# A change to a kernel

A Trainium2 kernel in raw Bass. Each change is traced through the code before it is run; then its result is given, and at the end why.

## The inputs

The reference program's inputs, by name, type and shape:

~~~text
L0_attn_X: float32 [8, 512, 128]
L0_attn_W_in: float32 [128, 4096]
L0_attn_b_in: float32 [4096]
L0_attn_W_out: float32 [1024, 128]
L0_attn_b_out: float32 [128]
L0_ffn_W1: float32 [8, 128, 512]
L0_ffn_b1: float32 [8, 512]
L0_ffn_W2: float32 [8, 512, 128]
L0_ffn_b2: float32 [8, 128]
L0_ffn_Wr: float32 [128, 8]
L0_ffn_br: float32 [8]
L1_attn_W_q: float32 [128, 128]
L1_attn_b_q: float32 [128]
L1_attn_W_k: float32 [128, 128]
L1_attn_b_k: float32 [128]
L1_attn_W_v: float32 [128, 128]
L1_attn_b_v: float32 [128]
L1_attn_W_o: float32 [128, 128]
L1_attn_b_o: float32 [128]
L1_ffn_w_router: float32 [128]
L1_ffn_w_block: float32 [128, 128]
~~~

## The kernel

This version passes the check below. Parts that the changes do not touch are left out, as marked.

~~~python
from contextlib import ExitStack
import numpy as np
import concourse.bass as bass
from concourse import mybir
ALU = mybir.AluOpType
ACT = mybir.ActivationFunctionType
AX = mybir.AxisListType
F32 = mybir.dt.float32
F32R = mybir.dt.float32r
P = 128
B, T, D = 8, 512, 128
NC = T // P
H0, E0 = 16, 64
PAIRS = H0 // 2
QUADS = H0 // 4
ATT_EPS = 1e-4
LN_EPS = 1e-5
NE, FF = 8, 512
NF = FF // P
# ... lines 20 to 23 left out
NQ = B * QUADS
HR = 6
def build(nc, a, out):
# ... lines 27 to 31 left out
    rwd = scratch("routing", (2, NE, T))
    with ExitStack() as ctx:
        def both(name, shape):
            return ctx.enter_context(nc.sbuf_tensor(name, shape, F32))
        ident = both("ident", [P, P])
        b1, b2 = both("b1", [P, NE * NF]), both("b2", [P, NE])
        wr, br, etri = both("wr", [P, NE]), both("br", [P, NE]), both("etri", [P, NE, NE])
        stats_f, mv_f = both("stats_f", [P, NC, 6]), both("mv_f", [P, NC, 2])
        std_f, rstd_f = both("std_f", [P, NC]), both("rstd_f", [P, NC])
        lg, pr = both("lg", [P, NC, NE]), both("pr", [P, NC, NE])
        m4, i4 = both("m4", [P, NC]), both("i4", [P, NC])
        gt, eq = both("gt", [P, NC, NE, NE]), both("eq", [P, NC, NE, NE])
        rank, rw = both("rank", [P, NC, NE]), both("rw", [P, NC, NE])
        holder = both("holder2", [P, 1])
        front = holder, b1, b2, wr, br, etri, stats_f, mv_f, std_f, rstd_f, lg, pr, m4, i4, gt, eq, rank, rw
        first = build_attention(nc, ctx, a, ident, x1, dsum, drec)
        build_rest(nc, ctx, a, ident, front, x1, rwd, out, first)
def product(nc, out, lhsT, rhs, start=True, stop=True):
# ... lines 50 to 55 stand in the diff
            return own.enter_context(nc.sbuf_tensor(name, shape, dt))
        def psum(name, shape):
            return own.enter_context(nc.psum_tensor(name, shape, F32))
        def sem(name):
            return ctx.enter_context(nc.semaphore(name))
        wqkg = [sb("wqkg_h", [P, PAIRS, 3, P], F32R), sb("wqkg_l", [P, PAIRS, 3, P], F32R)]
        wv = [sb("wv_h", [P, H0 * E0], F32R), sb("wv_l", [P, H0 * E0], F32R)]
        bv = sb("bv", [P, H0 * E0])
        xs = [sb("xh", [P, 2, T], F32R), sb("xl", [P, 2, T], F32R)]
        xa = sb("xa", [P, NC, D])
        query = sb("query", [P, 3, T])
        key = sb("key", [P, 3, T])
        sqq = sb("sqq", [P, 2, T])
# ... lines 69 to 85 left out
        wout = sb("wout", [P, PAIRS, D])
        bqkg = sb("bqkg", [P, PAIRS, 3])
        bout = sb("bout", [P, 1])
        ones = sb("ones", [P, 32])
        gT = sb("gT", [P, PAIRS, T])
        hT = sb("hT", [P, 2, 2, T])
        vt = sb("vt", [P, NC, H0 * E0])
        wsum = sb("wsum", [P, 4, T])
        srow = sb("srow", [P, T])
        ssum = sb("ssum", [P, 4 * T // P])
        srec = sb("srec", [P, 4 * T // P])
        oT = sb("oT", [P, T])
        xc = sb("xc", [P, NC, D])
        sc = psum("sc", [P, 2, 2, T])
        pj = psum("pj", [P, 3, T])
        av = psum("av", [P, T])
        s_w_in = sem("s_w_in")
# ... lines 103 to 109 stand in the diff
        s_xa = sem("s_xa")
        s_stats = sem("s_stats")
        s_mv = sem("s_mv")
        s_std = sem("s_std")
        s_rstd = sem("s_rstd")
        s_xn = sem("s_xn")
        s_xs = sem("s_xs")
        s_pj = sem("s_pj")
        s_pj_free = sem("s_pj_free")
        s_sq = sem("s_sq")
        s_row = sem("s_row")
        s_high = sem("s_high")
        s_sc = sem("s_sc")
        s_d2 = sem("s_d2")
        s_sqrt = sem("s_sqrt")
        s_ln = sem("s_ln")
        s_w = sem("s_w")
        s_added = sem("s_added")
        s_av = sem("s_av")
        s_gated = sem("s_gated")
        s_sum_out = sem("s_sum_out")
        s_sum_in = sem("s_sum_in")
        s_rec = sem("s_rec")
        s_rec_out = sem("s_rec_out")
        s_bc = sem("s_bc")
# ... lines 135 to 141 stand in the diff
        def bank_uses(j, k):
            names = []
            b, q = divmod(j, QUADS)
            if j + 1 < NQ:
                names += [("p", j + 1, i) for i in (((Q0, K0), (Q1, K1), (G0,), (G1,))[k])]
            if k == 0 and 0 <= j - 2 < NQ:
                names.append(("sum", j - 2))
            if k == 1 and q == 1 and b < B:
                names += [("v", b, n) for n in range(4, 8)]
            if k == 1 and 0 <= j - 3 < NQ:
                names.append(("out", j - 3))
            if k == 2 and q == 2 and b >= 1:
                names.append(("out_t", b - 1))
            if k == 2 and q == 2 and b + 1 < B:
                names += [("turn", b + 1, h) for h in range(2)]
            if k == 2 and j + 1 < NQ:
                names += [("q2", j + 1), ("k2", j + 1)]
            if k == 3 and q == 0 and b < B:
                names += [("v", b, n) for n in range(4)]
            return names
        use = {("turn", 0, 0): 0, ("turn", 0, 1): 1}
        for j in PERIODS:
            for k in range(SLOTS):
                for name in bank_uses(j, k):
                    use[name] = len(use)
        def weights_to_split():
            n, first = PAIRS * 3 * P, PAIRS * 3 * P // QUADS
# ... lines 169 to 176 stand in the diff
                sp.dma_start(tile[:, :, :], X[b]).then_inc(sem, 16)
            load_x(xa, 0, s_xa)
            sp.dma_start(ident[:, :], a["c_ident"]).then_inc(s_ident, 16)
            n = PAIRS * 3 * P
            staged = w[:, 1].rearrange("p u c t -> p (u c t)")
# ... lines 182 to 192 stand in the diff
            def normalizer(j):
                q = j % QUADS
                sp.wait_ge(s_pj_free, use["sum", j] + 1)
                sp.dma_start(dsum[q], srow[0:P:32, :]).then_inc(s_sum_out, 16)
                sp.wait_ge(s_sum_out, 16 * (j + 1))
                sp.dma_start(ssum[:, :], dsum[q].rearrange("u t -> (u t)").rearrange("(p k) -> p k", p=P)).then_inc(s_sum_in, 16)
                sp.wait_ge(s_rec, j + 1)
                sp.dma_start(drec[q].rearrange("r v t -> (r v t)").rearrange("(p k) -> p k", p=P), srec[:, :]).then_inc(s_rec_out, 16)
                sp.wait_ge(s_rec_out, 16 * (j + 1))
                for v in range(2):
                    sp.dma_start(hT[64 * v:64 * v + 64, j % 2, :, :],
                                 drec[q, :, v, :].partition_broadcast(64)).then_inc(s_bc, 16)
            def store_x1(b):
                sp.wait_ge(s_pj_free, use["out_t", b] + 1)
                sp.dma_start(x1[b], xc[:, :, :]).then_inc(s_x1_out, 16)
                sp.wait_ge(s_x1_out, 16 * (b + 1))
            for j in range(NQ - 3):
                normalizer(j)
                b, q = divmod(j, QUADS)
                if q == 0 and b >= 1:
                    store_x1(b - 1)
                    load_x(xc, b, s_xc)
                if q == 2 and b + 2 < B:
                    sp.wait_ge(s_pj, use["turn", b + 1, 1] + 1)
                    load_x(xa, b + 2, s_xa)
            return normalizer, store_x1
        def gpsimd(pool):
            nc.gpsimd.memset(ones[:, :], 1.0).then_inc(s_ones, 1)
            nc.gpsimd.memset(head[:, :, :], 0.0).then_inc(s_ones, 1)
# ... lines 222 to 227 stand in the diff
                if j >= 1:
                    pool.wait_ge(s_pj, use["q2", j - 1] + 1)
                nc.gpsimd.tensor_tensor(sqq[:, r, :], query[:, g % 3, :], query[:, g % 3, :], ALU.mult).then_inc(s_sq, 1)
                pool.wait_ge(s_pj_free, use["p", j, 3 * r + 1] + 1)
                if j >= 1:
                    pool.wait_ge(s_pj, use["k2", j - 1] + 1)
                nc.gpsimd.tensor_tensor(sqk[:, r, :], key[:, g % 3, :], key[:, g % 3, :], ALU.mult).then_inc(s_sq, 1)
            def add_chunks(j, u):
                n = 3 * (4 * j + u)
                pool.wait_ge(s_w, 4 * j + u + 1)
                if j >= 1:
                    pool.wait_ge(s_pj, use["sum", j - 1] + 1)
                nc.gpsimd.tensor_tensor(wsum[:, u, :], w[:, j % 2, u, 0, :], w[:, j % 2, u, 1, :], ALU.add).then_inc(s_added, 1)
# ... lines 241 to 249 left out
            for j in range(-1, NQ):
# ... lines 251 to 255 left out
                if j == -1:
                    for k, (source, hi, lo) in enumerate(weights_to_split()[1:]):
                        pool.wait_ge(s_rest_h, k + 1)
                        nc.gpsimd.tensor_tensor(lo, source, hi.bitcast(F32), ALU.subtract).then_inc(s_rest_l, 1)
# ... lines 260 to 263 left out
        def tensor(pe):
            def bank(name):
                n = use[name]
# ... lines 267 to 269 left out
            def turn(b):
                pe.wait_ge(s_xn, NC * (b + 1))
                for h in range(2):
                    n = bank(("turn", b, h))
                    for c in range(2 * h, 2 * h + 2):
                        m = nc.tensor.transpose(pj[:, n, c % 2 * P:(c % 2 + 1) * P], xa[:, c, :], ident[:, :])
                    m.then_inc(s_pj, 1)
            def values(b, n):
                c, h = divmod(n, 2)
                if n == 0 and b == 0:
                    pe.wait_ge(s_rest_l, 2)
                product(nc, pj[:, bank(("v", b, n)), :], [x[:, b % 2, c * P:(c + 1) * P] for x in xs],
                        [v[:, h * T:(h + 1) * T] for v in wv]).then_inc(s_pj, 1)
            def projection(j, i):
# ... lines 284 to 291 stand in the diff
                n = bank((name, j))
                pe.wait_ge(s_sq, 4 * j + 4)
                for u in range(4):
                    m = nc.tensor.matmul(pj[32 * u:32 * u + 32, n, :], head[:, u // 2, :], squares[:, u % 2, :],
                                         start=True, stop=True)
                m.then_inc(s_pj, 1)
# ... lines 298 to 303 stand in the diff
                    c = 2 * k % NC + i
                    if 8 * j + 2 * k >= 2:
                        pe.wait_ge(s_d2, 8 * j + 2 * k + i - 1)
                    for v in range(2):
                        nc.tensor.matmul(sc[:, i, v, :], krow[halves[v], j % 2, g % 2, c * P:(c + 1) * P],
                                         qrow[halves[v], j % 2, :], start=True, stop=False)
                for i in range(2):
                    c = 2 * k % NC + i
                    for v in range(2):
                        m = nc.tensor.matmul(sc[:, i, v, :], key[halves[v], g % 3, c * P:(c + 1) * P],
                                             query[halves[v], g % 3, :], start=False, stop=True)
                    m.then_inc(s_sc, 1)
            def weighted_values(j, r):
                g = 2 * (j % QUADS) + r
                pe.wait_ge(s_w, 4 * j + 2 * r + 2)
                if j % QUADS == 0 and r == 0:
                    pe.wait_ge(s_pj_free, use["v", j // QUADS, 7] + 1)
                if 2 * j + r >= 1:
                    pe.wait_ge(s_gated, 2 * j + r)
                for c in range(NC):
                    for v in range(2):
                        m = nc.tensor.matmul(av[64 * v:64 * v + 64, :], vt[:, c, (2 * g + v) * E0:(2 * g + v + 1) * E0],
                                             w[:, j % 2, 2 * r + v, c, :], start=(c == 0), stop=(c == NC - 1))
# ... lines 327 to 332 stand in the diff
                m.then_inc(s_pj, 1)
            def last_sums():
                n = bank(("sum", NQ - 1))
                pe.wait_ge(s_w, 4 * NQ)
                for c in range(NC):
                    for u in range(4):
                        m = nc.tensor.matmul(pj[32 * u:32 * u + 32, n, :], ones[:, :], w[:, (NQ - 1) % 2, u, c, :],
                                             start=(c == 0), stop=(c == NC - 1))
# ... lines 341 to 346 stand in the diff
                                         start=(r == 0), stop=(r == 1))
                m.then_inc(s_pj, 1)
            def turn_output(b):
                n = bank(("out_t", b))
                pe.wait_ge(s_pj_free, use["out", QUADS * b + QUADS - 1] + 1)
                for c in range(NC):
                    m = nc.tensor.transpose(pj[:, n, c * P:(c + 1) * P], oT[:, c * P:(c + 1) * P], ident[:, :])
                m.then_inc(s_pj, 1)
            def step(j, k):
                b, q = divmod(j, QUADS)
                if 0 <= j < NQ:
                    distances(j, k)
                if j + 1 < NQ:
                    for i in ((Q0, K0), (Q1, K1), (G0,), (G1,))[k]:
# ... lines 361 to 363 left out
                if k == 1 and q == 1 and b < B:
                    for n in range(4, 8):
                        values(b, n)
                if k == 1 and 0 <= j - 3 < NQ:
                    output(j - 3)
                if k == 2 and 0 <= j - 1 < NQ:
                    weighted_values(j - 1, 0)
                if k == 2 and q == 2 and b >= 1:
                    turn_output(b - 1)
                if k == 2 and q == 2 and b + 1 < B:
                    turn(b + 1)
                if k == 2 and j + 1 < NQ:
                    squared_lengths(j + 1, "q2", sqq)
                    squared_lengths(j + 1, "k2", sqk)
                if k == 3 and 0 <= j - 1 < NQ:
                    weighted_values(j - 1, 1)
                if k == 3 and q == 0 and b < B:
# ... lines 381 to 389 stand in the diff
                    step(j, k)
            return weighted_values, sums, last_sums, output, turn_output
        def vector(dve):
            def bank(name):
                n = use[name]
                dve.wait_ge(s_pj, n + 1)
                return n % 3
            def norm_stats(b):
                dve.wait_ge(s_xa, 16 * (b + 1))
                layernorm_stats(nc, dve, xa, 0, stats, mv, b, s_stats, s_mv, holder[:, :])
            def norm_apply(b):
                layernorm_apply(nc, dve, xa, 0, xa, mv, std[:, :], rstd[:, :], b, s_std, s_rstd, s_xn)
            def turned(b):
                for h in range(2):
                    n = bank(("turn", b, h))
                    half = slice(h * T // 2, (h + 1) * T // 2)
                    nc.vector.tensor_copy(xs[0][:, b % 2, half], pj[:, n, 0:T // 2]).then_inc(s_xs, 1)
                    dve.wait_ge(s_xs, 2 * b + h + 1)
                    nc.vector.tensor_tensor(xs[1][:, b % 2, half], pj[:, n, 0:T // 2], xs[0][:, b % 2, half].bitcast(F32),
# ... lines 409 to 414 stand in the diff
                q = j % QUADS
                r, part = divmod(i, 3)
                s = (2 * j + r) % 3
                source, bias = pj[:, bank(("p", j, i)), :], bqkg[:, 2 * q + r, part:part + 1]
                if part == 0:
                    nc.vector.tensor_scalar(query[:, s, :], source, bias, -2.0, ALU.add, ALU.mult).then_inc(s_pj_free, 1)
                elif part == 1:
                    nc.vector.tensor_scalar(key[:, s, :], source, bias, None, ALU.add).then_inc(s_pj_free, 1)
                else:
                    if j >= QUADS:
                        dve.wait_ge(s_hT, j - QUADS + 1)
                    nc.vector.tensor_scalar(gT[:, 2 * q + r, :], source, bias, None, ALU.add).then_inc(s_pj_free, 1)
            def row_factors():
                dve.wait_ge(s_ident, 16)
                nc.vector.tensor_reduce(row[:, :, :], ident[:, :].rearrange("p (v r k) -> p r k v", v=2, r=2)[:, :, 0:4, :],
                                        AX.X, ALU.add).then_inc(s_row, 1)
                dve.wait_ge(s_row, 1)
                nc.vector.tensor_tensor(row_one[:, :, :], row[:, :, 0:4:2], row[:, :, 1:4:2], ALU.subtract).then_inc(s_row, 1)
# ... lines 433 to 441 left out
            def high_rows(source, factor, one):
                nc.vector.tensor_scalar(high[:, :], source, factor, one, ALU.mult, ALU.add).then_inc(s_high, 1)
            def query_rows(j):
                if j >= 1:
                    dve.wait_ge(s_pj_free, use["k2", j - 1] + 1)
                source = pj[:, bank(("q2", j)), :]
                high_rows(source, both_any[:, 0:1], both_one[:, 1:2])
                dve.wait_ge(s_high, 4 * j + 1)
                if j >= 2:
                    dve.wait_ge(s_sc, 8 * (j - 1))
                nc.vector.scalar_tensor_tensor(qrow[:, j % 2, :], source, row_low[:, 0:1], high[:, :].bitcast(F32),
                                               ALU.mult, ALU.subtract).then_inc(s_pj_free, 1)
            def key_rows(j):
                dve.wait_ge(s_pj_free, use["q2", j] + 1)
                source = pj[:, bank(("k2", j)), :]
                for r in range(2):
                    if r == 1:
                        dve.wait_ge(s_high, 4 * j + 3)
                    high_rows(source, row_any[:, r, 1:2], row_one[:, r, 0:1])
                    dve.wait_ge(s_high, 4 * j + 2 * r + 2)
                    nc.vector.scalar_tensor_tensor(krow[:, j % 2, r, :], source, row[:, r, 3:4], high[:, :].bitcast(F32),
                                                   ALU.mult, ALU.subtract).then_inc((s_high, s_pj_free)[r], 1)
# ... lines 464 to 472 left out
            def weighted_values(j, r):
                g = 2 * (j % QUADS) + r
                dve.wait_ge(s_av, 2 * j + r + 1)
                dve.wait_ge(s_pj_free, use["p", j, 3 * r + 2] + 1)
                nc.vector.tensor_tensor(gT[:, g, :], av[:, :], gT[:, g, :], ALU.mult).then_inc(s_gated, 1)
            def sums(j):
                if j >= 1:
                    dve.wait_ge(s_sum_out, 16 * j)
                nc.vector.tensor_scalar(srow[:, :], pj[:, bank(("sum", j)), :], ATT_EPS, None, ALU.add).then_inc(s_pj_free, 1)
# ... lines 482 to 484 left out
            def output(j):
                n = bank(("out", j))
                if j % QUADS == 0:
                    nc.vector.tensor_scalar(oT[:, :], pj[:, n, :], bout[:, 0:1], None, ALU.add).then_inc(s_pj_free, 1)
                else:
                    dve.wait_ge(s_pj_free, use["out", j - 1] + 1)
                    nc.vector.tensor_tensor(oT[:, :], oT[:, :], pj[:, n, :], ALU.add).then_inc(s_pj_free, 1)
            def add_output(b):
                n = bank(("out_t", b))
                dve.wait_ge(s_xc, 16 * (b + 1))
                nc.vector.tensor_tensor(xc[:, :, :], xc[:, :, :], pj[:, n, :].rearrange("p (c d) -> p c d", c=NC),
                                        ALU.add).then_inc(s_pj_free, 1)
            def step(j, k):
# ... lines 498 to 502 left out
                if j + 1 < NQ:
                    for i in ((Q0, K0), (Q1, K1), (G0,), (G1,))[k]:
# ... lines 505 to 509 left out
                if k == 1 and q == 1 and b < B:
                    for n in range(4, 8):
                        values(b, n)
# ... lines 513 to 518 left out
                if k == 2 and q == 2 and b >= 1:
                    add_output(b - 1)
                if k == 2 and 0 <= j - 2 < NQ:
                    reciprocals(j - 2)
                if k == 2 and q == 2 and b + 1 < B:
                    turned(b + 1)
                if k == 2 and j + 1 < NQ:
                    query_rows(j + 1)
                if k == 3 and 0 <= j - 1 < NQ:
                    weighted_values(j - 1, 1)
                if k == 3 and q == 0 and b < B:
                    for n in range(4):
                        values(b, n)
# ... lines 532 to 544 stand in the diff
            return step, weighted_values, sums, reciprocals, output, add_output
        def scalar(act):
            def square_roots(j):
                for u in range(4):
                    r, v = divmod(u, 2)
                    act.wait_ge(s_d2, 8 * j + 4 * r + 4)
                    nc.scalar.activation(w[:, j % 2, u, :, :], w[:, j % 2, u, :, :], ACT.Sqrt).then_inc(s_sqrt, 1)
            def logarithm(j, u):
                act.wait_ge(s_sqrt, j * 4 + u + 1)
                nc.scalar.activation(w[:, j % 2, u, :, :], w[:, j % 2, u, :, :], ACT.Ln, bias=ATT_EPS).then_inc(s_ln, 1)
            def power(j, u):
                act.wait_ge(s_ln, j * 4 + u + 1)
                nc.scalar.activation(w[:, j % 2, u, :, :], w[:, j % 2, u, :, :], ACT.Exp, scale=-2.0).then_inc(s_w, 1)
            def weights(j):
                b, q = divmod(j, QUADS)
                square_roots(j)
                if q == 1 and b + 1 < B:
                    root(nc, act, std[:, :], mv, b + 1, s_mv, s_std)
                nc.scalar.preload_act_table_set("natural_log_exp_and_others")
                logarithm(j, 0)
                for u in range(4):
                    if u < 3:
# ... lines 567 to 575 stand in the diff
        signals = {"use": use, "pj": s_pj, "pj_free": s_pj_free, "d2": s_d2, "added": s_added, "gated": s_gated, "x1_out": s_x1_out}
        return sync, gpsimd, tensor, vector, scalar, signals
def layernorm_stats(nc, dve, x, b, stats, mv, n, s_stats, s_mv, holder):
    nc.vector.memset(holder, 0.0)
    for c in range(NC):
        nc.vector.bn_stats(stats[:, c, :], chunk(x, b, c)).then_inc(s_stats, 1)
    dve.wait_ge(s_stats, NC * (n + 1))
    nc.vector.memset(holder, 0.0)
    for c in range(NC):
        nc.vector.bn_aggr(mv[:, c, :], stats[:, c, :]).then_inc(s_mv, 1)
def layernorm_apply(nc, dve, x, b, xn, mv, std, rstd, n, s_std, s_rstd, s_xn):
    dve.wait_ge(s_std, n + 1)
    nc.vector.reciprocal(rstd, std).then_inc(s_rstd, 1)
    dve.wait_ge(s_rstd, n + 1)
    for c in range(NC):
        nc.vector.tensor_scalar(xn[:, c, :], chunk(x, b, c), mv[:, c, 0:1], rstd[:, c:c + 1],
                                ALU.subtract, ALU.mult).then_inc(s_xn, 1)
# ... lines 593 to 597 left out
def build_rest(nc, ctx, a, ident, front, x1, rwd, out, first):
    att_sync, att_gpsimd, att_tensor, att_vector, att_scalar, att = first
    use = att["use"]
    holder, b1, b2, wr, br, etri, stats_f, mv_f, std_f, rstd_f, lg, pr, m4, i4, gt, eq, rank, rw = front
    with ExitStack() as own:
# ... lines 603 to 606 left out
        w1 = sb("w1", [P, NE, FF])
        w2 = sb("w2", [P, NE * NF, D])
        hr = sb("hr", [P, HR, T])
        x_first = sb("x_first", [P, NC, D])
        rwT = sb("rwT", [NE, T])
        w1s = [sb("w1_h", [P, NE, FF], F32R), sb("w1_l", [P, NE, FF], F32R)]
# ... lines 613 to 615 left out
        ye = sb("ye", [P, T])
        rb0 = sb("rb0", [P, NE, T])
        yT = sb("yT", [P, T])
        x = sb("x", [P, B * NC, D])
        rb1 = sb("rb1", [P, NE, T])
# ... lines 621 to 650 left out
        w2s = [sb("w2_h", [P, NE * NF // 2, D], F32R), sb("w2_l", [P, NE * NF // 2, D], F32R)]
# ... lines 652 to 658 left out
        names = """w2s lo chain_l eps_dec in_x in_b2 in_rest_x in_last_x in_front in_tail ones2 w1s chain_f chain_t
                 stats_f mv_f std_f rstd_f xn_f turn_f xT_f logits exp rw rwT_ps rwT rwd rb xs z hr y ye ya yT_ps
                 stats_t mv_t std_t rstd_t xn_t turn_t xT_t qT_ps qT kv_ps kv kvm_ps kvm nd_ps o1 o1T_ps o1T y1_ps
                 score_col score_ps blk gel res out_dma""".split()
        S = {n: ctx.enter_context(nc.semaphore("r_" + n)) for n in names}
        in_w1 = [ctx.enter_context(nc.semaphore(f"s_in_w1_{e}")) for e in range(NE)]
        in_w2 = [ctx.enter_context(nc.semaphore(f"s_in_w2_{e}")) for e in range(NE)]
        NU = NE * NF
        AHEAD = 6
        front_loads = [
            (wr[:, :], a["Wr"]), (br[:, :], a["br"].partition_broadcast(P)),
            (etri[:, :, :], a["c_etri"]), (b1[:, :], a["b1"]),
        ]
        tail_loads = [
            (wq[:, :], a["W_q"]), (bq[:, :], a["b_q"].rearrange("(p o) -> p o", o=1)),
            (wkv[:, :], a["W_kv"]), (bkv[:, :], a["b_kv"].partition_broadcast(P)),
            (wo[:, :], a["W_o"]), (bo[:, :], a["b_o"].partition_broadcast(P)),
            (wrt[:, :], a["w_router"].partition_broadcast(P)), (wblk[:, :], a["w_block"]),
# ... lines 677 to 680 left out
        LATE = B - 2
# ... lines 682 to 685 left out
        def gel_of(t):
            return spare(0) if t == LATE else o1[:, :, :]
        def res_of(t):
            return spare(1) if t == LATE else prod[:, :, :]
        def score_row(t):
            return z[:, 0, :] if t == LATE else tb[:, 1, :]
        def block_bank(t):
            return z[:, 1, :] if t == LATE else tb[:, 0, :]
        def over(t, n):
            t = t[tuple(slice(None) for _ in t.shape)]
            return t.unsqueeze(len(t.shape)).to_broadcast(list(t.shape) + [n])
        def every(t, n):
            t = t[tuple(slice(None) for _ in t.shape)]
            return t.unsqueeze(1).to_broadcast([t.shape[0], n] + list(t.shape[1:]))
        def in_parts(n):
            return n >= NU and n % 2 == 1
# ... lines 702 to 706 left out
        def _(sp):
# ... lines 708 to 712 left out
            def spread_routing(f):
# ... lines 714 to 719 left out
                sp.dma_start(rb[f % 2][:, :, :], rwd[f % 2].partition_broadcast(P)).then_inc(S["rb"], 16)
# ... lines 721 to 723 left out
            sp.wait_ge(att["pj_free"], use["p", NQ - 1, 5] + 1)
# ... lines 725 to 729 left out
            load_experts(range(4, NE))
# ... lines 731 to 733 left out
            sp.wait_ge(att["pj"], use["sum", NQ - 1] + 1)
# ... lines 735 to 750 left out
        def _(pool):
# ... lines 752 to 757 left out
            for n in range(NU + 1, B * NU, 2):
                m = n // 2
                pool.wait_ge(S["hr"], n + 1)
                nc.gpsimd.tensor_tensor(hrs[1][:, m % (HR // 2), :], hr[:, n % HR, :],
                                        hrs[0][:, m % (HR // 2), :].bitcast(F32), ALU.subtract).then_inc(S["lo"], 1)
        @block.scalar
        def _(act):
            def root_f(f):
                root(nc, act, std_f[:, :], mv_f, f, S["mv_f"], S["std_f"])
            def turned_f(f):
                act.wait_ge(S["turn_f"], f + 1)
                nc.scalar.copy(xT_f[:, :], front_bank(f)).then_inc(S["xT_f"], 1)
# ... lines 770 to 772 left out
            def turned_routing(f):
# ... lines 774 to 776 left out
                nc.scalar.copy(rwT[:, :], front_bank(f)[0:NE, :]).then_inc(S["rwT"], 1)
            def root_t(t, n):
                root(nc, act, std_t[:, :], mv_t, 2 * t + n, S["mv_t"], S["std_t"])
            def turned_t(t, n):
                act.wait_ge(S["turn_t"], 2 * t + n + 1)
                nc.scalar.copy(xT_t[:, :], ta[:, :]).then_inc(S["xT_t"], 1)
# ... lines 783 to 785 left out
            def turned_o1(t):
                act.wait_ge(S["o1T_ps"], t + 1)
                nc.scalar.copy(o1T[:, :], ta[:, :]).then_inc(S["o1T"], 1)
            def gelu(t):
                act.wait_ge(S["blk"], t + 1)
                if t == LATE:
                    act.wait_ge(S["ye"], NE * (t + 1))
                nc.scalar.activation(gel_of(t), block_bank(t).rearrange(nat, c=NC), ACT.Gelu_apprx_tanh).then_inc(S["gel"], 1)
            def hidden(n):
                act.wait_ge(S["z"], n + 1)
                if in_parts(n):
                    if n == NU + 1:
                        act.wait_ge(att["x1_out"], 16 * B)
                    nc.scalar.activation(hrs[0][:, n // 2 % (HR // 2), :], z[:, n % 2, :], ACT.Relu,
                                         bias=b1[:, n % NU:n % NU + 1])
                nc.scalar.activation(hr[:, n % HR, :], z[:, n % 2, :], ACT.Relu, bias=b1[:, n % NU:n % NU + 1]).then_inc(S["hr"], 1)
            def step(b, k):
# ... lines 803 to 830 left out
                if b < B and b * NU + k >= AHEAD:
                    hidden(b * NU + k)
# ... lines 833 to 853 left out
            for b in range(B + 2):
                for k in range(NU):
                    step(b, k)
        @block.tensor
        def _(pe):
            def turn_f(f):
# ... lines 860 to 866 left out
                for c in range(NC):
                    m = nc.tensor.transpose(front_bank(f)[:, c * P:(c + 1) * P], xn_f[:, c, :], ident[:, :])
                m.then_inc(S["turn_f"], 1)
            def logits(f):
                pe.wait_ge(S["xT_f"], f + 1)
                for c in range(NC):
                    m = nc.tensor.matmul(front_bank(f)[:, c * NE:(c + 1) * NE], xT_f[:, c * P:(c + 1) * P], wr[:, :],
                                         start=(c == 0), stop=True, skip_group_check=True)
                m.then_inc(S["logits"], 1)
            def turn_routing(f):
                pe.wait_ge(S["rw"], f + 1)
                for c in range(NC):
                    m = nc.tensor.transpose(front_bank(f)[0:NE, c * P:(c + 1) * P], rw[:, c, :], ident[:, :])
                m.then_inc(S["rwT_ps"], 1)
            def turn_sum(t):
                pe.wait_ge(S["ya"], (NE - 1) * (t + 1))
                pe.wait_ge(S["rwT"], min(t + 2, B))
                for c in range(NC):
                    m = nc.tensor.transpose(fa[:, c * P:(c + 1) * P], yT[:, c * P:(c + 1) * P], ident[:, :])
                m.then_inc(S["yT_ps"], 1)
            def turn_t(t, n):
                pe.wait_ge(S["xn_t"], NC * (2 * t + n + 1))
                for c in range(NC):
                    m = nc.tensor.transpose(ta[:, c * P:(c + 1) * P], xn_of(t)[:, c, :], ident[:, :])
                m.then_inc(S["turn_t"], 1)
            def qkv(t):
                if t >= 1:
                    pe.wait_ge(S["chain_t"], N_T * t - (N_R if t > LATE else 0))
# ... lines 895 to 911 left out
                m.then_inc(S["nd_ps"], 1)
            def turn_o1(t):
                pe.wait_ge(S["o1"], t + 1)
                for c in range(NC):
                    m = nc.tensor.transpose(ta[:, c * P:(c + 1) * P], o1[:, c, :], ident[:, :])
                m.then_inc(S["o1T_ps"], 1)
            def linear_output(t):
                pe.wait_ge(S["o1T"], t + 1)
                for c in range(NC):
                    m = nc.tensor.matmul(tb[:, 0, c * P:(c + 1) * P], o1T[:, c * P:(c + 1) * P], wo[:, :],
                                         start=(c == 0), stop=True, skip_group_check=True)
                m.then_inc(S["y1_ps"], 1)
# ... lines 924 to 930 stand in the diff
            def processed(t):
                pe.wait_ge(S["xT_t"], 2 * t + 2)
                for c in range(NC):
                    m = nc.tensor.matmul(block_bank(t)[:, c * P:(c + 1) * P], xT_t[:, c * P:(c + 1) * P], wblk[:, :],
                                         start=(c == 0), stop=True, skip_group_check=True)
                m.then_inc(S["blk"], 1)
            def hidden(n):
                b, k = n // NU, n % NU
                if k == 0:
                    pe.wait_ge(S["xs"], 2 * b + 2)
                if n >= 2:
                    pe.wait_ge(S["hr"], n - 1)
# ... lines 943 to 946 left out
            def expert(n):
                b, k, g, i = n // NU, n % NU, n // NF, n % NF
                if i == 0 and g >= 2:
                    pe.wait_ge(S["ye"], g - 1)
                if b == 0 and i == 0:
                    pe.wait_ge(in_w2[g], 16)
                if n == NF:
                    pe.wait_ge(S["rwT"], 1)
                if n == NU + 1:
                    pe.wait_ge(S["w2s"], NE * NF)
                pe.wait_ge(S["hr"], n + 1)
                if in_parts(n):
                    pe.wait_ge(S["lo"], (n - NU) // 2 + 1)
                    m = product(nc, y[:, g % 2, :], [w[:, k // 2, :] for w in w2s],
                                [v[:, n // 2 % (HR // 2), :] for v in hrs], start=False, stop=(i == NF - 1))
                else:
# ... lines 963 to 993 stand in the diff
                    if k == 17:
                        logits(f)
                    if k == 24:
                        turn_routing(f)
                if (b, k) == (0, 1):
                    turn_routing(0)
                if (b, k) == (0, 2):
                    weighted_values(NQ - 1, 1)
                if (b, k) == (0, 3):
                    last_sums()
                if (b, k) == (0, 7):
                    output(NQ - 2)
                if (b, k) == (0, 16):
                    output(NQ - 1)
                if (b, k) == (0, 18):
                    turn_output(B - 1)
                if b < B:
                    n = b * NU + k
                    expert(n)
                    if n + AHEAD < B * NU:
                        hidden(n + AHEAD)
            weighted_values, sums, last_sums, output, turn_output = att_tensor(pe)
# ... lines 1016 to 1023 stand in the diff
                hidden(n)
            for b in range(B + 2):
                for k in range(NU):
                    step(b, k)
        @block.vector
        def _(dve):
            V = nc.vector
            place = {}
            def link(chain, ins):
                place[chain] = place.get(chain, 0) + 1
                ins.then_inc(S[chain], 1)
                dve.wait_ge(S[chain], place[chain])
            def front_stats(f):
# ... lines 1037 to 1040 left out
                source, i = (x, f) if f else (x_first, 0)
                layernorm_stats(nc, dve, source, i, stats_f, mv_f, f, S["stats_f"], S["mv_f"], holder[:, :])
            def front_norm(f):
                source, i = (x, f) if f else (x_first, 0)
                layernorm_apply(nc, dve, source, i, xn_f, mv_f, std_f[:, :], rstd_f[:, :], f, S["std_f"], S["rstd_f"], S["xn_f"])
# ... lines 1046 to 1049 left out
            def lr(t, ins):
                link("chain_l" if t == LATE else "chain_t", ins)
            def softmax_start(f):
                dve.wait_ge(S["logits"], f + 1)
                lf(f, V.tensor_tensor(lg[:, :, :], front_bank(f)[:, 0:NC * NE].rearrange("p (c e) -> p c e", c=NC),
                                      every(br, NC), ALU.add))
                lf(f, V.tensor_reduce(m4[:, :], lg[:, :, :], AX.X, ALU.max))
                lf(f, V.tensor_tensor(lg[:, :, :], lg[:, :, :], over(m4, NE), ALU.subtract))
            def softmax_end(f):
# ... lines 1059 to 1061 left out
                lf(f, V.tensor_tensor(pr[:, :, :], pr[:, :, :], over(i4, NE), ALU.mult))
            def expert_ranks(f):
                pj_ = pr[:, :, :].unsqueeze(2).to_broadcast([P, NC, NE, NE])
                pe_ = over(pr, NE)
# ... lines 1066 to 1069 left out
            def routing(f):
# ... lines 1071 to 1074 left out
                V.tensor_tensor(rw[:, :, :], rw[:, :, :], over(i4, NE), ALU.mult).then_inc(S["rw"], 1)
            def hand_over(f):
# ... lines 1077 to 1079 left out
                V.tensor_tensor(xs[1][:, f % 2, :], xT_f[:, :], xs[0][:, f % 2, :].bitcast(F32), ALU.subtract).then_inc(S["xs"], 1)
# ... lines 1081 to 1116 left out
            def token_scores(t):
                dve.wait_ge(S["xn_t"], NC * (2 * t + 2))
                if t >= 1:
                    dve.wait_ge(S["out_dma"], 16 * min(t, LATE))
# ... lines 1121 to 1143 left out
            def split_w1(e):
# ... lines 1145 to 1147 left out
                V.tensor_tensor(w1s[1][:, e, :], w1[:, e, :], w1s[0][:, e, :].bitcast(F32), ALU.subtract).then_inc(S["w1s"], 1)
            def split_w2(e):
                chunks = slice(NF // 2 * e, NF // 2 * (e + 1))
                source = w2[:, NF * e + 1:NF * (e + 1):2, :]
                V.tensor_copy(w2s[0][:, chunks, :], source).then_inc(S["w2s"], NF // 2)
                dve.wait_ge(S["w2s"], NF * e + NF // 2)
                V.tensor_tensor(w2s[1][:, chunks, :], source, w2s[0][:, chunks, :].bitcast(F32),
                                ALU.subtract).then_inc(S["w2s"], NF // 2)
            def weigh(g):
                b, e = g // NE, g % NE
# ... lines 1158 to 1162 left out
                elif g >= 2:
                    dve.wait_ge(S["ya"], (NE - 1) * b + e - 1)
                V.scalar_tensor_tensor(yT[:, :] if e == 0 else ye[:, :], y[:, g % 2, :], b2[:, e:e + 1],
                                       rb[b % 2][:, e, :], ALU.add, ALU.mult).then_inc(S["ye"], 1)
            def add_weighed(g):
                b, e = g // NE, g % NE
                if e:
                    dve.wait_ge(S["ye"], g + 1)
                    V.tensor_tensor(yT[:, :], yT[:, :], ye[:, :], ALU.add).then_inc(S["ya"], 1)
            def step(b, k):
                t, u, f = b - 1, b - 2, b + 1
                n = b * NU + k
                if k % NF == 1 and 0 <= n // NF - 2 < B * NE:
                    weigh(n // NF - 2)
                if k % NF == 2 and 0 <= n // NF - 2 < B * NE:
                    add_weighed(n // NF - 2)
                if 0 <= u < B and u != LATE:
# ... lines 1180 to 1185 left out
                if 0 <= t < B:
# ... lines 1187 to 1195 left out
                    if k == 11:
                        tail_norm(t, 0)
                        if u == LATE:
# ... lines 1199 to 1202 left out
                    if k == 19:
                        decayed_keys(t)
                        if u == LATE:
                            token_ranks(u, NC - 1)
                            kept(u)
                    if k == 21:
                        mask_heads(t)
                        if u == LATE:
# ... lines 1211 to 1237 left out
                if (b, k) == (0, 4):
                    weighted_values(NQ - 1, 1)
                    sums(NQ - 1)
                    for e in range(5, NE):
# ... lines 1242 to 1281 left out
            for b in range(B + 2):
                for k in range(NU):
                    step(b, k)
def constants():
# ... lines 1286 to 1292 left out
    e = np.arange(NE)
    etri = np.broadcast_to((e[None, :] < e[:, None]).astype(f), (P, NE, NE)).copy()
    j = np.arange((2 * NC - 1) * P) - (NC - 1) * P
    ttri = (j[None, :] < np.arange(P)[:, None]).astype(f)
    dec = np.exp(-np.arange(T, dtype=f) / f(T)).astype(f).reshape(NC, P).T.copy()
    return {"c_ident": np.eye(P, dtype=f), "c_nsel": nsel, "c_hmask": hmask, "c_etri": etri, "c_ttri": ttri, "c_dec": dec}
def kernel(**inputs):
# ... lines 1300 to 1302 left out
    win = i["L0_attn_W_in"].reshape(D, PAIRS, 2, 4, E0)
    bin_ = i["L0_attn_b_in"].reshape(PAIRS, 2, 4, E0)
    arrays = {
# ... lines 1306 to 1308 left out
        "W_v": win[:, :, :, 2].reshape(D, H0 * E0),
        "b_v": bin_[:, :, 2].reshape(H0 * E0),
        "W_out": i["L0_attn_W_out"], "b_out": i["L0_attn_b_out"],
        "W1": i["L0_ffn_W1"], "b1": i["L0_ffn_b1"].reshape(NE * NF, P).T,
# ... lines 1313 to 1327 left out
~~~

## The check

Each version is built for the chip and then run in the instruction-level simulator with its race detector on. The run must end, and the outputs must be finite and agree with the reference within bounds. A version can fail by a data race, a semaphore race, a deadlock, NaN or inf, wrong values, a read of memory that it has not written, or a refusal by the build. The simulator fills memory that was never written with NaN and refuses most reads of bytes that still belong to an earlier tile.

## Change 1, to the kernel above

~~~diff
--- before.py
+++ after.py
@@ -50,6 +50,9 @@
     for i, (u, v) in enumerate(((0, 0), (1, 0), (0, 1))):
         m = nc.tensor.matmul(out, lhsT[u], rhs[v], start=start and i == 0, stop=stop and i == 2)
     return m
+def fill(nc, bank, ident, n):
+    for i in range(n):
+        nc.tensor.matmul(bank[:, i % NC * P:(i % NC + 1) * P], ident[:, :], ident[:, :], start=True, stop=True)
 def build_attention(nc, ctx, a, ident, x1, dsum, drec):
     with ExitStack() as own:
         def sb(name, shape, dt=F32):
@@ -103,7 +106,9 @@
         s_rest_in = sem("s_rest_in")
         s_rest_h = sem("s_rest_h")
         s_rest_l = sem("s_rest_l")
+        s_wv_in = sem("s_wv_in")
         s_in = sem("s_in")
+        s_late_in = sem("s_late_in")
         s_ident = sem("s_ident")
         s_wsplit = sem("s_wsplit")
         s_ones = sem("s_ones")
@@ -135,7 +140,7 @@
         s_hT = sem("s_hT")
         s_xc = sem("s_xc")
         s_x1_out = sem("s_x1_out")
-        N_IN = 4
+        N_LATE = 3
         PERIODS = range(-1, NQ + 3)
         SLOTS = 4
         Q0, K0, G0, Q1, K1, G1 = range(6)
@@ -169,8 +174,9 @@
             staged = w[:, 1].rearrange("p u c t -> p (u c t)")
             qkg = [m[:, :, :, :].rearrange("p g i e -> p (g i e)") for m in wqkg]
             return ((staged[:, 0:first], qkg[0][:, 0:first], qkg[1][:, 0:first]),
-                    (staged[:, first:n], qkg[0][:, first:], qkg[1][:, first:]),
-                    (staged[:, n:n + H0 * E0], wv[0][:, :], wv[1][:, :]))
+                    (staged[:, first:2 * first], qkg[0][:, first:2 * first], qkg[1][:, first:2 * first]),
+                    (staged[:, n:n + H0 * E0], wv[0][:, :], wv[1][:, :]),
+                    (staged[:, 2 * first:n], qkg[0][:, 2 * first:], qkg[1][:, 2 * first:]))
         def sync(sp):
             X = a["X"].rearrange("(b c p) d -> b p c d", c=NC, p=P)
             def load_x(tile, b, sem):
@@ -182,11 +188,11 @@
             W = a["W_qkg"].rearrange("p g i e -> p (g i e)")
             sp.dma_start(staged[:, 0:n // QUADS], W[:, 0:n // QUADS]).then_inc(s_w_in, 16)
             sp.dma_start(bqkg[:, :, :], a["b_qkg"]).then_inc(s_in, 16)
-            sp.dma_start(bv[:, :], a["b_v"].partition_broadcast(P)).then_inc(s_in, 16)
-            sp.dma_start(wout[:, :, :], a["W_out"].rearrange("(g p) d -> p g d", p=P)).then_inc(s_in, 16)
-            sp.dma_start(bout[:, :], a["b_out"].rearrange("(p o) -> p o", o=1)).then_inc(s_in, 16)
             sp.dma_start(staged[:, n // QUADS:n], W[:, n // QUADS:]).then_inc(s_rest_in, 16)
-            sp.dma_start(staged[:, n:n + H0 * E0], a["W_v"]).then_inc(s_rest_in, 16)
+            sp.dma_start(staged[:, n:n + H0 * E0], a["W_v"]).then_inc(s_wv_in, 16)
+            sp.dma_start(bv[:, :], a["b_v"].partition_broadcast(P)).then_inc(s_late_in, 16)
+            sp.dma_start(wout[:, :, :], a["W_out"].rearrange("(g p) d -> p g d", p=P)).then_inc(s_late_in, 16)
+            sp.dma_start(bout[:, :], a["b_out"].rearrange("(p o) -> p o", o=1)).then_inc(s_late_in, 16)
             load_x(xc, 0, s_xc)
             sp.wait_ge(s_pj, use["turn", 0, 1] + 1)
             load_x(xa, 1, s_xa)
@@ -222,6 +228,10 @@
             pool.wait_ge(s_ones, 2)
             for v in range(2):
                 nc.gpsimd.memset(head[64 * v:64 * v + 64, v, :], 1.0).then_inc(s_ones, 1)
+            source, hi, lo = weights_to_split()[0]
+            pool.wait_ge(s_ones, 4)
+            pool.wait_ge(s_wsplit, 1)
+            nc.gpsimd.tensor_tensor(lo, source, hi.bitcast(F32), ALU.subtract).then_inc(s_wsplit, 1)
             def squares(j, r):
                 g = 2 * j + r
                 pool.wait_ge(s_pj_free, use["p", j, 3 * r] + 1)
@@ -284,8 +294,8 @@
                 b, q = divmod(j, QUADS)
                 if q == 0 and i == Q0:
                     pe.wait_ge(s_pj_free, use["turn", b, 1] + 1)
-                if j == 1 and i == Q0:
-                    pe.wait_ge(s_rest_l, 1)
+                if i == Q0 and j in (1, 2):
+                    pe.wait_ge(s_rest_l, 2 * j - 1)
                 product(nc, pj[:, bank(("p", j, i)), :], [m[:, 2 * q + i // 3, i % 3, :] for m in wqkg],
                         [x[:, b % 2, :] for x in xs]).then_inc(s_pj, 1)
             def squared_lengths(j, name, squares):
@@ -298,6 +308,8 @@
             def distances(j, k):
                 g = 2 * j + k // 2
                 if k == 0:
+                    pe.wait_ge(s_high, 4 * j + 3)
+                if k == 2:
                     pe.wait_ge(s_pj_free, use["k2", j] + 1)
                 halves = [slice(64 * v, 64 * v + 64) for v in range(2)]
                 for i in range(2):
@@ -327,6 +339,8 @@
                 m.then_inc(s_av, 1)
             def sums(j):
                 n = bank(("sum", j))
+                if j == NQ - 2:
+                    fill(nc, pj[:, n, :], ident, 10)
                 pe.wait_ge(s_added, 12 * (j + 1))
                 for u in range(4):
                     m = nc.tensor.matmul(pj[32 * u:32 * u + 32, n, :], ones[:, :], wsum[:, u, :], start=True, stop=True)
@@ -341,6 +355,10 @@
                 m.then_inc(s_pj, 1)
             def output(j):
                 n = bank(("out", j))
+                if j == 0:
+                    pe.wait_ge(s_late_in, 16 * N_LATE)
+                if j == NQ - 3:
+                    fill(nc, pj[:, n, :], ident, 4)
                 pe.wait_ge(s_hT, j + 1)
                 for r in range(2):
                     m = nc.tensor.matmul(pj[:, n, :], wout[:, 2 * (j % QUADS) + r, :], hT[:, j % 2, r, :],
@@ -381,9 +399,10 @@
                     for n in range(4):
                         values(b, n)
             pe.wait_ge(s_ident, 16)
+            fill(nc, pj[:, use["turn", 0, 0], :], ident, 12)
             turn(0)
+            fill(nc, pj[:, use["turn", 0, 1] + 1, :], ident, 5)
             pe.wait_ge(s_wsplit, 2)
-            pe.wait_ge(s_in, 16 * N_IN)
             pe.wait_ge(s_ones, 4)
             for j in range(-1, NQ):
                 for k in range(SLOTS):
@@ -409,6 +428,8 @@
                                             ALU.subtract).then_inc(s_pj_free, 1)
             def values(b, n):
                 c, h = divmod(n, 2)
+                if b == 0 and n == 0:
+                    dve.wait_ge(s_late_in, 16 * N_LATE)
                 cols = slice(h * T, (h + 1) * T)
                 nc.vector.tensor_tensor(vt[:, c, cols], pj[:, bank(("v", b, n)), :], bv[:, cols], ALU.add).then_inc(s_pj_free, 1)
             def projection(j, i):
@@ -532,13 +553,8 @@
             norm_stats(0)
             norm_apply(0)
             turned(0)
-            source, hi, lo = weights_to_split()[0]
-            dve.wait_ge(s_w_in, 16)
-            nc.vector.tensor_copy(hi, source).then_inc(s_wsplit, 1)
-            dve.wait_ge(s_wsplit, 1)
-            nc.vector.tensor_tensor(lo, source, hi.bitcast(F32), ALU.subtract).then_inc(s_wsplit, 1)
-            dve.wait_ge(s_in, 16 * N_IN)
             row_factors()
+            dve.wait_ge(s_in, 16)
             for j in range(-1, NQ - 1):
                 for k in range(SLOTS):
                     step(j, k)
@@ -567,9 +583,14 @@
                         logarithm(j, u + 1)
                     power(j, u)
             root(nc, act, std[:, :], mv, 0, s_mv, s_std)
-            act.wait_ge(s_rest_in, 32)
-            for source, hi, lo in weights_to_split()[1:]:
-                nc.scalar.copy(hi, source).then_inc(s_rest_h, 1)
+            (first, first_hi, _), (second, second_hi, _), (values, values_hi, _), (rest, rest_hi, _) = weights_to_split()
+            act.wait_ge(s_w_in, 16)
+            nc.scalar.copy(first_hi, first).then_inc(s_wsplit, 1)
+            act.wait_ge(s_rest_in, 16)
+            nc.scalar.copy(second_hi, second).then_inc(s_rest_h, 1)
+            act.wait_ge(s_wv_in, 16)
+            nc.scalar.copy(values_hi, values).then_inc(s_rest_h, 1)
+            nc.scalar.copy(rest_hi, rest).then_inc(s_rest_h, 1)
             for j in range(NQ - 1):
                 weights(j)
             return square_roots, logarithm, power
@@ -924,7 +945,7 @@
             def scores(t):
                 pe.wait_ge(S["score_col"], t + 1)
                 if t == LATE:
-                    pe.wait_ge(S["hr"], B * NU - 1)
+                    pe.wait_ge(S["hr"], B * NU)
                 for c in range(NC):
                     m = nc.tensor.transpose(score_row(t)[:, c * P:(c + 1) * P], score[:, c:c + 1].to_broadcast([P, P]), ident[:, :])
                 m.then_inc(S["score_ps"], 1)
@@ -963,31 +984,45 @@
                     m = nc.tensor.matmul(y[:, g % 2, :], w2[:, k, :], hr[:, n % HR, :], start=(i == 0), stop=(i == NF - 1))
                 if i == NF - 1:
                     m.then_inc(S["y"], 1)
+            def idle(t, n):
+                if t == B - 1:
+                    fill(nc, z[:, 0, :], ident, n)
             def step(b, k):
                 t, u, f = b - 1, b - 2, b + 1
                 if 0 <= u < B:
                     if k == 0:
+                        if u == LATE:
+                            scores(u)
                         processed(u)
                 if 0 <= t < B:
                     if k == 3:
+                        idle(t, 4)
                         turn_sum(t)
+                        idle(t, 14)
                     if k == 10:
                         if t == 0:
                             pe.wait_ge(S["in_tail"], 16 * len(tail_loads))
                         turn_t(t, 0)
+                        idle(t, 2)
                     if k == 13:
                         qkv(t)
+                        idle(t, 3)
                     if k == 16:
                         keys_values(t)
+                        idle(t, 2)
                     if k == 18:
                         numerators(t)
+                        idle(t, 5)
                     if k == 20:
                         turn_o1(t)
+                        idle(t, 2)
                     if k == 23:
                         linear_output(t)
+                        idle(t, 15)
                     if k == 29:
                         turn_t(t, 1)
-                        scores(t)
+                        if t != LATE:
+                            scores(t)
                 if f < B:
                     if k == 14:
                         turn_f(f)
@@ -1016,8 +1051,10 @@
             sums(NQ - 2)
             output(NQ - 3)
             turn_f(0)
+            fill(nc, z[:, 0, :], ident, 3)
             pe.wait_ge(S["in_front"], 16 * len(front_loads))
             logits(0)
+            fill(nc, z[:, 0, :], ident, 4)
             for n in range(AHEAD):
                 if n == 2:
                     weighted_values(NQ - 1, 0)
~~~

### Trace

1. The hunks, in order.
- `fill` is added: n matmuls of `ident` by `ident` into 128-column slices of one bank, each with start and stop.
- New semaphores `s_wv_in` and `s_late_in`; `N_IN = 4` becomes `N_LATE = 3`.
- `weights_to_split` returns four parts. The DMAs of `W_v`, `bv`, `wout` and `bout` change semaphore and order.
- gpsimd takes over the first low split; scalar takes over the first high copy and makes three more.
- `projection` waits on `s_rest_l` at j = 1 and 2. `distances` waits on `s_high` at k = 0 and on `k2` at k = 2.
- Fills go into `pj` banks in `sums`, `output` and the prologue.
- DVE waits move: `s_late_in` in `values`, `s_in` 16 after `row_factors`.
- `scores(LATE)` moves to (b, k) = (8, 0) with wait `hr` >= `B * NU`. `idle` fills `z[:, 0, :]` when t = 7, and two fills into `z` come before `hidden(0)`.

2. Shape of `fill`. Slices 0, 128, 256 and 384 of 512 fp32 columns stay inside one 2 KiB bank. `ident` is fp32 in SBUF, and TensorE writes PSUM, so the operands are legal. Every matmul starts and stops its own group.

3. First split. Part one is columns 0:768 (3072/4). ACT waits `s_w_in` 16, copies, and `s_wsplit` = 1. Pool waits 1, subtracts, and `s_wsplit` = 2. PE waits 2. The order is a single chain. Pool needs nothing from PE before this, and ACT needs only `s_mv` before it, so no cycle appears.

4. Remaining splits. ACT raises `s_rest_h` for second, values, rest: 1, 2, 3. Pool's loop over `[1:]` has the same order and waits k + 1. `projection(1, Q0)` waits `s_rest_l` 1 (columns 768:1536, pairs 2 and 3, which are 2q and 2q + 1 at q = 1). `values(0, 0)` waits 2, and `projection(2, Q0)` waits 3. Each meets the part it reads. The rest copy reads DMA data covered by `s_rest_in` 16, now the sole increment there.

5. Can `w[:, 1]` be overwritten by the j = 1 distances while `rest` is still read from it? Rest is floats 1536:3072 of slot 1; u = 1, c = 0..1 is 2048:3071, so they overlap. `distances(1, 0)` precedes the wait for 3 in `projection(2, Q0)`. It does, however, need `s_high` 7, hence `squared_lengths(1, ...)`, which waits `s_sq` 8. The squares for j = 1 are issued by pool after its j == -1 subtractions, and each Pool core works through its instructions in turn, so full completion of the later squares covers the earlier reads. ACT's reads are covered by `s_rest_h`. The overlap is ordered.

6. Late inputs. `bv` is first read by DVE in `values(0, 0)`, which waits 48. `bout` is read in `output(0)`, later on DVE. `wout` is read on PE after its own wait of 48 at j == 0. `bqkg` is read after `s_in` 16, now the only increment on it. All three removed waits have replacements.

7. `distances`. For j, `query_rows` gives `s_high` 4j + 1, and `key_rows` gives 4j + 2, then 4j + 3 from the r = 0 `krow` write. k = 0 and 1 use g = 2j, so `krow[..., 0, :]` is enough. `key_rows` itself waits on `q2` first, so `qrow` is ready too. k = 2 waits for `k2`, the r = 1 write. The value 4j + 3 names exactly the needed write.

8. `pj` fills. The prologue writes bank 0 before `turn(0)`, and bank 2 before use number 2, which is `("p", 0, Q0)`; nobody has read either yet. In `sums` and `output`, the fill comes after `bank(...)` and before the real start matmul, on PE's in-order matmul stream. These fills leave no live data behind.

9. Fills into `z` before `hidden(0)`. `z` may share banks with `sc` or others once `own` closes. The waits inside `turn_f` (lines 860 to 866) and the allocation of `z` are left out, so no claim is made here.

10. `idle`. B = 8 and LATE = 6. `idle` acts only when t = 7, i.e. b = 8, so u = 6 = LATE. At (8, 0) PE runs `scores(6)`: `score_row(6)` is `z[:, 0, :]`, and the transposes write all 512 columns of that bank. `processed(6)` writes `z[:, 1, :]`. `hr` 256 orders both against the last `hidden` reads. At (8, 3), `idle(7, 4)` calls `fill(nc, z[:, 0, :], ident, 4)`: four slices, the same whole bank, with identity values. More fills follow at k = 3, 10, 13, 16, 18, 20 and 23.

11. Is the score row already consumed by then? Neither `fill` nor `idle` waits on anything. Between (8, 0) and (8, 3), no printed PE wait names a DVE read that follows `score_ps`; `expert` and `hidden` no longer run at b = 8. On DVE, `token_ranks(u, NC - 1)` and `kept(u)` for LATE stand at (8, 19), after `decayed_keys(7)`. Earlier chunks fall before that.

12. Could the ranks read an SBUF copy instead? The body of `token_ranks` is left out. The printed frame argues against a copy: `score_row` moves to `z` for LATE alone, and `qkv(t)` waits `N_T * t - (N_R if t > LATE else 0)` on `chain_t`. Thus PE normally waits for the whole chain, ranks included, before reusing `tb`, and skips `N_R` links only because LATE's row is elsewhere. A bank set aside this way is needed if the ranks read it from PSUM late in b = 8.

13. Consequence. The DVE reads of `z[:, 0, :]` for the earlier chunks have no order against PE's fills behind `turn_sum(7)` at k = 3. The PE queue can reach them while DVE still works through its tail. The Trainium skill's PSUM page calls a TensorE write with a VectorE read in the same bank and quadrant at once a collision. Later readers would also take identity values as scores, but the unordered pair is met first.

14. Ranking. The handshakes of the attention part close. The fault is the `idle` fill over LATE's live score row, visible to a race detector on any timing; wrong ranks would come after. The residual doubt is the unprinted body of `token_ranks`. The forecast is a data race in PSUM between `fill` on PE and the LATE rank reads on DVE.

Verdict before the run: it fails with a data race (chance of passing: 19 in 100).

### Result

The version failed with a data race.

~~~text
PsumBankConflict: PSUM bank conflict (core 0): DVE READ(z) and the earlier PE WRITE(z) both use PSUM bank 0, partitions 0-31, and nothing orders them: the earlier instruction is PE instruction #4519 and engine DVE is only synchronized with PE instructions through #4505.
Prior Instruction I-10074 :  PE Matmult out=[dt.float32@z_set+128:[[1024, 128], [1, 128]]] in=[dt.float32@ident_set:[[128, 128], [1, 128]], dt.float32@ident_set:[[128, 128], [1, 128]]] start_tensor_calc=True stop_tensor_calc=True tile_size=(128, 128) tile_position=(0, 0) 
Current Instruction I-13953 : DVE TensorScalarPtr wait:S[r_score_ps]>=7 out=[dt.float32@w1_set:[[4096, 128], [1, 512]], dt.float32@above_set:[[8, 128], [1, 1]]] in=[dt.float32@z_set:[[1024, 128], [1, 512]], dt.float32@score_set:[[4, 128], [1, 1]]] op0=AluOpType.is_gt reverse0=False op1=AluOpType.add reverse1=False apply_transpose=False is_tensor_scalar_addr=False is_scalar_tensor_tensor=False is_tensor_tensor_scan=False negate_second_output=False 
~~~

## Trying a fix

Steps 10 to 13 found it. PE #4519 writes `z_set+128`, slice 1 of an `idle` fill; DVE, synchronized through #4505, reads `z` bank 0 after `r_score_ps` >= 7, the count of `scores(LATE)`. The fills need a dead bank: `y[:, 0, :]`, once `weigh(62)` has read it.

~~~diff
--- before.py
+++ after.py
@@ -987,5 +987,6 @@
             def idle(t, n):
                 if t == B - 1:
-                    fill(nc, z[:, 0, :], ident, n)
+                    pe.wait_ge(S["ye"], B * NE - 1)
+                    fill(nc, y[:, 0, :], ident, n)
             def step(b, k):
                 t, u, f = b - 1, b - 2, b + 1
~~~

The last expert groups are 62 in `y` bank 0 and 63 in bank 1. `ye` >= 63 counts `weigh(62)`, and `weigh(63)` raises `ye` only after `ya` 55, so the count is ordered. It adds no cycle: `turn_sum(7)` needs the later `ya` 56 anyway. The LATE score row then stays intact. The risks are a left-out tail use of `y` and a second fault hidden behind this one, such as in the moved `scores(LATE)`; both look modest. Chance of passing: 85 in 100.

The patched version passed the check.

The pass confirms that moving the `idle` fills to `y[:, 0, :]` behind `ye` >= 63 cures the fault; it was not run on a chip. The score row now stays intact. Only the first `idle` call needs the wait, since `turn_sum(7)` waits for the later `ya` 56. What is given up is a free start of the first four fills, which now wait for `weigh(62)`. No left-out tail use of `y` made the check fail.

## Why change 1 failed

The deciding rule comes from the message and the Trainium skill's PSUM page: PE and DVE accesses to one bank and quadrant must be ordered. Before the change no filler wrote `z[:, 0, :]` after `scores(LATE)`, so the row stood untouched until DVE had read it.

A chip would be harmed (not run): identity values can replace scores before they are compared, and by the same page an overlapping access can raise `PSUM_COLLISION` and return wrong data.

The trace in hindsight. The verdict before the run was right. Steps 10 and 11 decided it. Step 12 inferred the PSUM read from the `N_R` exception while `token_ranks` was left out; `in=[dt.float32@z_set...` in the message confirms it.

Step 6 miscounts: "All three removed waits". The diff removes two waits on `s_in` (PE and DVE), and five in all with `s_w_in`, `s_wsplit` 1 and `s_rest_in` 32; each still has cover. Step 5 partly rests on pool loop lines left out.

Step 9's doubt about the early `z` fills is not borne out: the patched version keeps them and passes, which settles it for the simulator alone.

To carry over. When filler matmuls are added on a PSUM bank taken to be idle, list every alias of that bank in each iteration in which the filler runs (here `score_row(LATE)` at b = 8), and find the wait that holds the filler until its last reader on another engine has finished.
